# A change to a kernel

A Trainium2 kernel in raw Bass. Each change is traced through the code before it is run; then its result is given, and at the end why.

## The inputs

From the reference program:

~~~python
kernel_name = 'mk_xattn_ffn_d1_seqx_r2_62bb82'
~~~

The reference program's inputs, by name, type and shape:

~~~text
x: float32 [2, 2048, 512]
ctx_1024: float32 [2, 128, 512]
L0_xattn_Wq: float32 [512, 512]
L0_xattn_Wkv: float32 [512, 1024]
L0_ffn_w_gate: float32 [1536, 512]
L0_ffn_w_up: float32 [1536, 512]
L0_ffn_w_down: float32 [512, 1536]
~~~

## The kernel

This version passes the check below. Parts that the changes do not touch are left out, as marked.

~~~python
from contextlib import ExitStack
import concourse.bass as bass
from concourse import mybir
P = 128
B, S, D = 2, 2048, 512
KV = 128
I = 1536
T = B * S
EPS = 1e-5
QMAX = 32767.0
TINY = 1e-12
BLK = 32
# ... lines 13 to 15 left out
OC = I // P
UPG = OC // 2
# ... lines 18 to 20 left out
NBLK = OC * D // BLK
# ... lines 22 to 27 left out
W_BANK = (0, 1, 2, 3, 4, 5, 6, 2, 3, 4, 5, 6)
W_ORDER = (2, 3, 0, 1, 7, 8, 4, 5, 6, 9, 10, 11)
W_EARLY = 2
W_LAST = 9
# ... lines 32 to 34 left out
def low_count(c):
    return W_ORDER.index(c) + 1
# ... lines 37 to 73 left out
    after, part_of, part_after, ring = {}, {t: 28 + t for t in range(4)}, {}, []
# ... lines 75 to 94 left out
def need(eng, sem, value):
    if isinstance(value, int) and value <= 0:
        return
    eng.wait_ge(sem, value)
def build(nc, x, ctx_in, wq_in, wkv_in, wg_in, wu_in, wd_in, out):
# ... lines 100 to 108 left out
    with ExitStack() as stack:
        def sem(name):
            return stack.enter_context(nc.semaphore(name))
        big = stack.enter_context(nc.sbuf_tensor("big", [P, 51200], F32))
# ... lines 113 to 129 left out
        wd_prep = part(HT0 + 2048, 6144).bitcast(F16).rearrange("p (l c n) -> p l c n", l=2, c=OC)
# ... lines 131 to 139 left out
        WD = part(U0, 6144).bitcast(F16).rearrange("p (l c n) -> p l c n", l=2, c=OC)
# ... lines 141 to 238 left out
        wt_mm, wt_hi, wt_lo, wd_st = sem("wt_mm"), sem("wt_hi"), sem("wt_lo"), sem("wd_st")
# ... lines 240 to 242 left out
        col_max, col_all = sem("col_max"), sem("col_all")
        xinv_d, hq_d, hhi_d, hlo_d = sem("xinv_d"), sem("hq_d"), sem("hhi_d"), sem("hlo_d")
        g_mm, g_ev, g_mx = sem("g_mm"), sem("g_ev"), sem("g_mx")
        g_st = [sem("g_st0"), sem("g_st1")]
        u_mm, u_ev, u_mx = sem("u_mm"), sem("u_ev"), sem("u_mx")
        u_st = [sem("u_st0"), sem("u_st1")]
        sign_ev = sem("sign_ev")
        sign_st = [sem("sign_st0"), sem("sign_st1")]
        g_ld = [sem(f"g_ld{j}") for j in range(N_LD)]
        ginv_d, qact_d, qdve_d, abs_d, sig_d, r_d, a_mx = (sem(n) for n in ("ginv_d", "qact_d", "qdve_d", "abs_d",
                                                                         "sig_d", "r_d", "a_mx"))
        p_st = [sem(f"p_st{k}") for k in range(4)]
        p_ld = [sem(f"p_ld{k}") for k in range(4)]
        sinv_d, bact_d, bdve_d = sem("sinv_d"), sem("bact_d"), sem("bdve_d")
        uinv_d, ra_d, o_mx = sem("uinv_d"), sem("ra_d"), sem("o_mx")
        c_ld = [sem(f"c_ld{x}") for x in range(8)]
        sign_ld = [sem(f"sign_ld{s}") for s in range(3)]
        us_d, hold_st, held_last = sem("us_d"), sem("hold_st"), sem("held_last")
        sgn_ld = [sem(f"sgn_ld{s}") for s in range(4)]
        sgn_d, pr_d, ph_d = sem("sgn_d"), sem("pr_d"), sem("ph_d")
        d1_mm, d1_ev, d1_use = sem("d1_mm"), sem("d1_ev"), sem("d1_use")
        d1_st = sem("d1_st")
        d1_ld = [sem("d1_ld0"), sem("d1_ld1")]
        last_ld = sem("last_ld")
        it_ld = [sem(f"it_ld{s}") for s in range(RING)]
        uq_d, oq_d, ohi_d, olo_d = sem("uq_d"), sem("oq_d"), sem("ohi_d"), sem("olo_d")
        so_d, rho_d = sem("so_d"), sem("rho_d")
        dn_mm, sn_mm, first_mm, fin_d = sem("dn_mm"), sem("sn_mm"), sem("first_mm"), sem("fin_d")
        x2_ld = [sem("x2_ld0"), sem("x2_ld1")]
        out_st = [sem("out_st0"), sem("out_st1")]
        block = stack.enter_context(nc.Block())
        def batch(g):
            return g // GPB
        def steps(n):
            return range((3 * n + 1) // 2, (3 * n + 4) // 2)
        def signs_given(n):
            m = n - B_UNIT - 2
            return 0 if m < 0 else min(2 * m if m <= 6 else 12 + 3 * (m - 6), NS)
        def held(n):
            return (p_st + [hold_st, held_last])[n - STAY]
        def held_stored(eng, n):
            eng.wait_ge(held(n), 16 if n >= STAY + 4 else 16 * (PARKED // 4) + 16)
        def h_turned(eng, g):
            eng.wait_ge((wd_turned, wu_turned)[g % 2], 16 * TI * ((g + 1) // 2))
        def slot_free(eng, c):
            eng.wait_ge(o_mx, c + 1)
            if c % 2 == 0:
                eng.wait_ge(ph_d, c // 2 + 1)
        def d1_stored(eng, m):
            eng.wait_ge(d1_st, 16 * m + 16)
        @block.sync
        def _(sp):
            sp.dma_start(ctx_sb, ctx_in.rearrange("b s d -> s b d")).then_inc(ctx_ld, 16)
            sp.dma_start(wq, wq_in.rearrange("(k p) n -> p k n", p=P)).then_inc(wq_ld, 16)
            sp.dma_start(wkv[:, :, 0:D], wkv_in.rearrange("(k p) n -> p k n", p=P)[:, :, 0:D]).then_inc(wk_ld, 16)
            sp.dma_start(wkv[:, :, D:2 * D], wkv_in.rearrange("(k p) n -> p k n", p=P)[:, :, D:2 * D]).then_inc(wv_ld, 16)
            for g in range(NG):
                sp.dma_start(X[:, g].rearrange("p i d -> p (i d)"), x_v[g // GPB, g % GPB]).then_inc(x_ld[g], 16)
                if 1 <= g < 3:
                    g = g - 1
                    c = slice(g * OC // 2, (g + 1) * OC // 2)
                    sp.dma_start(WN.rearrange("p (c d) -> p c d", c=OC)[:, c],
                                 wg_in.rearrange("(c p) d -> p c d", p=P)[:, c]).then_inc(wg_ld[g], 16)
            with nc.sync.Fori(0, NG) as g:
                sp.wait_ge(x2_d_s, TI * g + TI)
                sp.dma_start(x2_d[g], X[:, g].rearrange("p i d -> p (i d)")).then_inc(x2_st, 16)
            def turn_up_weights(l, k):
                sp.dma_start(WU[:, l, k].rearrange("p (c o) -> p c o", c=OC), W_NAT[:, l, k * I:(k + 1) * I],
                             transpose=True).then_inc(wu_turned, 16)
            def turn_down_weights(l, h):
                sp.dma_start(wd_prep[:, l, :, h * P:(h + 1) * P], W_NAT[:, l, h * I:(h + 1) * I],
                             transpose=True).then_inc(wd_turned, 16)
            def turn_half(u):
                g = u // 2 + 1
                turned = hx[:, g % 2].rearrange("p (k i t) -> p k i t", k=KC, i=TI)
                if u % 2 == 0:
                    sp.wait_ge(hq_d, KC + g)
                    need(sp, hlo_d, KC + g - 2 if g > 2 else 0)
                for i in range(u % 2 * 2, u % 2 * 2 + 2):
                    sp.dma_start(turned[:, :, i], hq[:, g % 2, i * D:(i + 1) * D],
# ... lines 323 to 329 stand in the diff
                    if g == 4 and n >= 2:
                        turn_up_weights(0, n - 2)
                        turn_up_weights(1, n - 2)
                    if g == 6 and 2 <= n:
                        sp.wait_ge(wt_lo, 2 * OC + 3 * n - 3)
                        turn_down_weights(0, n - 2)
                        turn_down_weights(1, n - 2)
                    sp.wait_ge(g_ev, g * UPG + n + 1)
                    sp.dma_start(gate_d[g * UPG + n], gate_out[:, n % 2]).then_inc(g_st[n % 2], 16)
                    sp.wait_ge(sign_ev, g * UPG + n + 1)
                    sp.dma_start(sign_d[g * UPG + n], (sign_early if g < 3 else sign_late)[:, n % 2]).then_inc(sign_st[n % 2], 16)
                    if g * UPG + n < 2 * (NG - 1):
                        turn_half(g * UPG + n)
            for g in range(4):
                park_gate(g)
            sp.wait_ge(wt_lo, 2 * OC)
            sp.dma_start(WN.rearrange("p (h n) -> p h n", h=KC),
                         wd_in.rearrange("(h p) n -> p h n", p=P)).then_inc(wn_ld[2], 16)
            for g in range(4, NG - 1):
                park_gate(g)
            sp.wait_ge(wd_turned, 16 * (2 * KC + H_EVEN))
            sp.dma_start(wd_d, wd_prep.rearrange("p l c n -> p (l c n)")).then_inc(wd_st, 16)
            def fetch_gate(i):
                need(sp, g_ld[(i - 6) % N_LD], 16 * ((i - 6) // N_LD))
                sp.dma_start(place(i), gate_d[tile_of(i)]).then_inc(g_ld[(i - 6) % N_LD], 16)
            def park_sign(n):
                sp.wait_ge(sign_ev, n + 1)
                sp.dma_start(sign_d[n], sign_late[:, n % 2]).then_inc(sign_st[n % 2], 16)
            for s in range(2):
                sp.wait_ge(g_st[s], 16 * STAY // 2)
            for i in range(6, 9):
                fetch_gate(i)
            for n in range(STAY, STAY + 3):
                park_sign(n)
            sp.wait_ge(wd_st, 16)
            for i in range(9, 12):
                fetch_gate(i)
            park_sign(STAY + 3)
            for i in range(12, 15):
                fetch_gate(i)
            for n in range(STAY + 4, NU):
                park_sign(n)
            sp.wait_ge(g_mx, STAY)
            fetch_gate(15)
            sp.wait_ge(g_mm, NU)
            for i in range(17, KEPT):
                fetch_gate(i)
            for s in range(2):
                sp.wait_ge(sign_st[s], 16 * NU // 2)
            fetch_gate(16)
            def refill(i):
                x = BENCH[i - KEPT]
                later = [j for j in range(i + 1, NU) if j >= KEPT and BENCH[j - KEPT] == x]
                if later:
                    sp.wait_ge(p_st[(i - KEPT) % 4], 16 * ((i - KEPT) // 4) + 16)
                    fetch_gate(later[0])
            def first_gates(n):
                for i in range(KEPT, NU):
                    x = BENCH[i - KEPT]
                    if x not in BENCH[:i - KEPT] and n == (30 if x == 8 else UPG * (x // 2 + 1) + 1):
                        sp.wait_ge(u_mm, UPG * (x // 2 + 1))
                        fetch_gate(i)
            def park_product(i):
                sp.wait_ge(a_mx, i + 1)
                k = i - KEPT
                need(sp, p_st[k % 4], 16 * (k // 4))
                sp.dma_start(prod_d[k], place(i)).then_inc(p_st[k % 4], 16)
            def park_up(n):
                sp.wait_ge(u_ev, n + 1)
                sp.dma_start(up_d[n], up_place(n)).then_inc(held(n) if n >= STAY else u_st[n % 2], 16)
            def fetch_product(k):
                x = BACK[k]
                if k == 0 or 10 <= k < 12:
                    sp.wait_ge(u_mm, UPG * (x // 2 + 1))
                else:
                    q = TURN.index(KEPT + BACK.index(x)) if x in BACK[:k] else TURN.index(KEPT + max(
                        j for j in range(len(BENCH)) if BENCH[j] == x))
                    sp.wait_ge((bact_d, bdve_d)[q % 2], q // 2 + 1)
                sp.wait_ge(p_st[k % 4], 16 * (k // 4) + 16)
                need(sp, p_ld[k % 4], 16 * (k // 4))
# ... lines 410 to 454 left out
            wd_v = wd_d.rearrange("p (l c n) -> p l c n", l=2, c=OC)
# ... lines 456 to 608 left out
        def _(pe):
# ... lines 610 to 653 left out
                need(pe, xt_ev, n - 1)
                for k in range(KC):
                    mm = turn(ps[:, n % 2, k * P:(k + 1) * P], X[:, n // TI, n % TI, k * P:(k + 1) * P])
                mm.then_inc(xt_mm, 1)
            def scores(n):
                g, i = n // TI, n % TI
                if i == 0:
                    need(pe, exp_d, TI * (g - 1))
                pe.wait_ge(xt_ev, n + 1)
                for k in range(KC):
                    mm = nc.tensor.matmul(ps[:, 2 + g % 2, i * P:(i + 1) * P], xTs[:, n % 2, k], M[:, k, batch(g)],
                                          start=(k == 0), stop=(k == KC - 1))
                mm.then_inc(sc_mm, 1)
            def turn_p(g):
                need(pe, pt_ev, g)
                for i in range(TI):
                    pe.wait_ge(exp_d, TI * g + i + 1)
                    mm = turn(ps[:, 4, i * P:(i + 1) * P], Pe[:, i])
                mm.then_inc(pt_mm, 1)
            def attend(n):
                pe.wait_ge(pt_ev, n // TI + 1)
                need(pe, x2_d_s, n - 1)
                mm = nc.tensor.matmul(ps[:, 5 + n % 2], PTs[:, n // TI % 2, n % TI], V[:, batch(n // TI)],
                                      start=True, stop=True)
                mm.then_inc(av_mm, 1)
            def turn_h(n):
                need(pe, ht_ev, n)
                pe.wait_ge(h2_d, n + 1)
                for k in range(KC):
                    mm = turn(ps[:, 7, k * P:(k + 1) * P], H[:, 0, n, k * P:(k + 1) * P])
                mm.then_inc(ht_mm, 1)
            def turn_weights(c):
                bank = W_BANK[c]
                pe.wait_ge(w_deq, (2 * c + 4) // 3)
                if bank == 4 and c < 5:
                    pe.wait_ge(pt_ev, NG)
                if bank > 4 and c < 7:
                    pe.wait_ge(x2_d_s, NT + bank - 6)
                if bank in W_BANK[:c]:
                    pe.wait_ge(wt_lo, low_count(W_BANK.index(bank)))
                for k in range(KC):
                    mm = turn(ps[:, bank, k * P:(k + 1) * P], WN[:, c * D + k * P:c * D + (k + 1) * P])
                mm.then_inc(wt_mm, 1)
            turn_x(0)
            pe.wait_ge(pro_ev, 12)
            for n in range(W_SLOT + W_LAST):
                if n + 1 < NT:
                    turn_x(n + 1)
                if n % TI == 2 and TI <= n < NT + TI:
                    turn_p(n // TI - 1)
                if n < NT:
                    scores(n)
                if PV_LAG <= n < NT + PV_LAG:
                    attend(n - PV_LAG)
                if W_SLOT <= n < W_SLOT + W_LAST:
                    if n == W_SLOT:
                        pe.wait_ge(xt_ev, NT)
                        pe.wait_ge(exp_d, NT)
                    turn_weights(n - W_SLOT)
                if H_LAG <= n < TI + H_LAG:
                    turn_h(n - H_LAG)
            def keep_warm(count, square, width, bank):
                for _ in range(count):
                    nc.tensor.matmul(ps[0:width, bank, 0:width], square, square, start=True, stop=True)
            keep_warm(4, ident, P, 7)
            pe.wait_ge(col_max, 2)
            nc.tensor.transpose(ps[0:1, 7, 0:P], col["hmx"], ident).then_inc(ht_mm, 1)
            pe.wait_ge(ht_ev, TI + 1)
            nc.tensor.transpose(col["hall"], h_row, ident[0:1, 0:1]).then_inc(col_all, 1)
            def unit(w, g, n, done):
                for j in range(2):
                    o = (2 * n + j) * P
                    for k in range(KC):
                        if done is g_mm and isinstance(g, int) and g + n + j == 0:
                            pe.wait_ge(hlo_d, k + 1)
                        for a, b in ((0, 0), (1, 0), (0, 1)):
                            mm = nc.tensor.matmul(ps[:, 2 * (n % 2) + j], w[:, a, k, o:o + P], XT[:, g, b, k],
                                                  start=(k == 0 and a + b == 0), stop=(k == KC - 1 and b == 1))
                mm.then_inc(done, 1)
            def product(w, g, mm_sem, ev_sem):
                for n in range(UPG):
                    need(pe, ev_sem, g * UPG + n - 1)
# ... lines 736 to 743 stand in the diff
                product(WG, g, g_mm, g_ev)
            gate(0)
            with nc.tensor.Fori(1, NG) as g:
                gate(g)
            pe.wait_ge(wu_turned, 16 * (2 * KC + H_ODD))
            def raise_unit(g, n):
                b = 2 * ((n + 2) % 4)
                for j in range(2):
                    o = (2 * (n % UPG) + j) * P
                    for k in range(KC):
                        for a, c in ((0, 0), (1, 0), (0, 1)):
                            mm = nc.tensor.matmul(ps[:, b + j], WU[:, a, k, o:o + P], XT[:, g, c, k],
                                                  start=(k == 0 and a + c == 0), stop=(k == KC - 1 and c == 1))
                mm.then_inc(u_mm, 1)
            for n in range(2 * UPG):
                if 2 <= n < 4:
                    pe.wait_ge(g_ev, NU - 4 + n + 1)
                need(pe, u_ev, n - 3)
                raise_unit(n // UPG, n)
            with nc.tensor.Fori(1, NG // 2) as t:
                for n in range(2 * UPG):
                    pe.wait_ge(u_ev, 2 * UPG * t + n - 3)
                    raise_unit(2 * t + n // UPG, n)
            def first_pass(j):
                b0 = 4 * (j % 2)
                need(pe, d1_ev, 2 * j - 2)
                for n in range(UPG):
                    t = UPG * j + n
                    if j == 0:
                        pe.wait_ge(wd_ld[n], 16)
                    pe.wait_ge(ph_d, t + 1)
                    for i in range(TI):
                        for c in range(2):
                            for b in range(2):
                                mm = nc.tensor.matmul(ps[:, b0 + i], halves[:, PART[t], c * 512 + i * P:c * 512 + i * P + P],
                                                      WD[:, b, 2 * n + c], start=(n == 0 and c + b == 0),
                                                      stop=(n == UPG - 1 and c + b == 2))
                        if n == UPG - 1 and i % 2:
                            mm.then_inc(d1_mm, 1)
            def down_whole(j):
                need(pe, fin_d, 4 * j - 2)
                if j == 0:
                    pe.wait_ge(d1_ev, 6)
                for n in range(UPG):
                    q = UPG * j + n
                    pe.wait_ge(ohi_d, q + 1)
                    pe.wait_ge(olo_d, q + 1)
                    for i in range(TI):
                        for c in range(2):
                            at = slice(c * 512 + i * P, c * 512 + i * P + P)
                            for a, b in ((0, 0), (0, 1), (1, 0)):
                                o = Qf[:, HALF[whole(q)], at] if a else hi_place(q)[:, at]
                                mm = nc.tensor.matmul(ps[:, i], o, WD[:, b, 2 * n + c], start=(n == 0 and c + a + b == 0),
                                                      stop=(n == UPG - 1 and c + a == 2))
                        if n == UPG - 1 and i % 2:
                            mm.then_inc(dn_mm, 1)
                    if q == 0:
                        mm.then_inc(first_mm, 1)
            def down_split(j):
                need(pe, fin_d, 4 * j)
                if j == 0:
                    pe.wait_ge(d1_ev, 2 * len(SPLIT))
                if j + 1 == len(SPLIT):
                    pe.wait_ge(rho_d, NS)
                    for i in range(TI):
                        for n in range(UPG):
                            for c in range(2):
                                at = slice(c * 512 + i * P, c * 512 + i * P + P)
                                mm = nc.tensor.matmul(ps[:, 4 + i], halves[:, PART[UPG * j + n], at], WD[:, 0, 2 * n + c],
                                                      start=(n == 0 and c == 0), stop=(n == UPG - 1 and c == 1))
                        mm.then_inc(sn_mm, 1)
                    return
                for n in range(UPG):
                    t = UPG * j + n
                    pe.wait_ge(rho_d, t + 1)
                    for i in range(TI):
                        for c in range(2):
                            at = slice(c * 512 + i * P, c * 512 + i * P + P)
                            mm = nc.tensor.matmul(ps[:, 4 + i], halves[:, PART[t], at], WD[:, 0, 2 * n + c],
                                                  start=(n == 0 and c == 0), stop=(n == UPG - 1 and c == 1))
# ... lines 824 to 834 left out
        def _(act):
# ... lines 836 to 878 left out
                                     bias=negm[:, n:n + 1]).then_inc(late_d, 1)
            def scale_late(n):
                act.wait_ge(rs2_d, NG)
                act.wait_ge(late_d, TI)
                act.wait_ge(hcol_d, NT // 2 + 2)
                nc.scalar.activation(H[:, NG - 1, n % TI], H[:, NG - 1, n % TI], ACT.Copy,
                                     scale=rs2[:, n:n + 1]).then_inc(late_d, 1)
            def take_hT(n):
                act.wait_ge(ht_mm, n + 1)
                t = n * P
                copy(first_h[:, :, t:t + P], ps[:, 7].rearrange("p (k t) -> p k t", k=KC)).then_inc(ht_ev, 1)
            def weights_hi(c, bank):
                act.wait_ge(wt_mm, c + 1)
                copy(WG[:, 0, :, c * P:(c + 1) * P], ps[:, bank].rearrange("p (k o) -> p k o", k=KC)).then_inc(wt_hi, 1)
            def natural_hi(m, c):
                if c == 0:
                    act.wait_ge(w_deq, 8 + 8 * m)
                    if m == 2:
                        act.wait_ge(wu_turned, 16 * (2 * KC + H_ODD))
                    else:
                        act.wait_ge(hq_d, KC + NG - 1)
                copy(natural(0, m, c), WN[:, c * D:(c + 1) * D].rearrange("p (k o) -> p k o", k=KC)).then_inc(wt_hi, 1)
            take_xT(0)
            for n in range(W_SLOT + W_LAST + 1):
                if n + 1 < NT:
                    take_xT(n + 1)
                if H_LAG < n <= TI + H_LAG:
                    take_hT(n - H_LAG - 1)
                if n % TI == 1 and TI <= n < NT + TI:
                    for i in (2, 3):
                        exps(n - 1 - TI + i)
                if X2_LAG < n <= NT + X2_LAG:
                    spread(n - X2_LAG - 1)
                    for i in LATE_AT.get(n, ()):
                        centre(NT - TI + i)
                if W_SLOT < n <= W_SLOT + W_LAST:
                    weights_hi(n - W_SLOT - 1, W_BANK[n - W_SLOT - 1])
                if n % TI == 0 and TI <= n < NT + TI:
                    for i in (0, 1):
                        exps(n - TI + i)
                if n % TI == 2 and TI <= n < NT + TI:
                    take_pT(n // TI - 1)
            act.wait_ge(xinv_d, 1)
            for k in range(KC):
                nc.scalar.activation(hq[:, 0, k * 512:(k + 1) * 512], first_h[:, k], ACT.Copy,
                                     scale=col["xinv"]).then_inc(hq_d, 1)
            def h_int(g):
                if g == 2:
                    act.wait_ge(hlo_d, KC)
                if g > 2:
                    h_turned(act, g - 2)
                if g + 1 == NG:
                    act.wait_ge(late_d, 2 * TI)
                nc.scalar.activation(hq[:, g % 2], H[:, g].rearrange("p i d -> p (i d)"), ACT.Copy,
                                     scale=col["xinv"]).then_inc(hq_d, 1)
            h_int(1)
            for n in range(NT - TI, NT):
                scale_late(n)
            def take_gate(g, turned=None):
                for n in range(UPG):
                    kept = isinstance(g, int) and g * UPG + n >= STAY
                    dst = shelf[:, SHELF[n]] if kept else gate_out[:, n % 2]
                    act.wait_ge(g_mm, g * UPG + n + 1)
                    if not kept:
                        need(act, g_mx, g * UPG + n - 1)
                    elif n == 0:
                        act.wait_ge(wd_turned, 16 * (2 * KC + H_EVEN))
                    if not kept and not (isinstance(g, int) and g == 0 and n < 2):
                        act.wait_ge(g_st[n % 2], 16 * (g * (UPG // 2) + n // 2))
                    copy(dst, ps[:, 2 * (n % 2):2 * (n % 2) + 2].rearrange("p b w -> p (b w)")).then_inc(g_ev, 1)
                    u = g * UPG + n if isinstance(g, int) else NU
                    if u % 2 and u < 2 * NG - 3:
                        h_int((u + 3) // 2)
                    if turned is not None:
                        for c in (range(2 * n, 2 * n + 2) if turned == 1 else range(3 * n, min(3 * n + 3, OC))):
                            natural_hi(turned, c)
                    act.wait_ge(g_ev, g * UPG + n + 1)
                    if not (isinstance(g, int) and g == 0 and n < 2):
                        act.wait_ge(sign_st[n % 2], 16 * (g * (UPG // 2) + n // 2))
                    early = u < 3 * UPG
# ... lines 959 to 966 stand in the diff
            take_gate(3, 1)
            with nc.scalar.Fori(4, 6) as g:
                take_gate(g)
            take_gate(6, 2)
            take_gate(7)
            def take_up(n):
                b = 2 * ((n + 2) % 4)
                act.wait_ge(u_mm, n + 1)
                if n < STAY:
                    need(act, u_mx, n - 1)
                    need(act, u_st[n % 2], 8 * (n - n % 2))
                else:
                    q = TURN.index(KEPT + BACK.index(HOLD[n - STAY]))
                    act.wait_ge((bact_d, bdve_d)[q % 2], q // 2 + 1)
                copy(up_place(n), ps[:, b:b + 2].rearrange("p b w -> p (b w)")).then_inc(u_ev, 1)
            def gate_ready(i):
                if i >= 6:
                    act.wait_ge(g_ld[(i - 6) % N_LD], 16 * ((i - 6) // N_LD) + 16)
            def gate_int(i):
                gate_ready(i)
                need(act, sig_d, i - 1)
                nc.scalar.activation(g_int[:, i % 2], place(i), ACT.Copy, scale=col["ginv"]).then_inc(qact_d, 1)
            def gate_abs(i):
                gate_ready(i)
                need(act, a_mx, i - 1)
                nc.scalar.activation(g_abs[:, i % 2], place(i), ACT.Abs, scale=col["ginv"]).then_inc(abs_d, 1)
            def sigmoid(i):
                if i % 3 == 0:
                    act.wait_ge(qact_d, i // 3 + 1)
                else:
                    act.wait_ge(qdve_d, 2 * (i // 3) + i % 3)
                act.wait_ge(abs_d, i + 1)
                nc.scalar.activation(place(i), g_int[:, i % 2], ACT.Sigmoid, scale=col["gsc"]).then_inc(sig_d, 1)
            def settle(q):
                i = TURN[q]
                if KEPT <= i < KEPT + PARKED:
                    act.wait_ge(p_ld[(i - KEPT) % 4], 16 * ((i - KEPT) // 4) + 16)
                if q >= 2:
                    d = TURN.index((q - 2) // 2)
                    act.wait_ge((bact_d, bdve_d)[d % 2], d // 2 + 1)
                nc.scalar.activation(Q[:, half_of(q)], turned_from(i), ACT.Copy, scale=col["sinv"]).then_inc(bact_d, 1)
            act.wait_ge(ginv_d, 1)
            for n in range(NU):
                if n < A_UNITS:
                    for i in steps(n):
                        if i % 3 == 0:
                            gate_int(i)
                        gate_abs(i)
                        sigmoid(i)
                if n == B_UNIT:
                    act.wait_ge(sinv_d, 1)
                if B_UNIT <= n < B_UNIT + 8:
                    for q in range(6 * (n - B_UNIT), 6 * (n - B_UNIT) + 6, 2):
                        settle(q)
                take_up(n)
            act.wait_ge(uinv_d, 1)
            for s in range(2):
                act.wait_ge(u_st[s], 16 * STAY // 2)
            def up_int(c):
                if c in LOADS:
                    l = LOADS.index(c)
                    act.wait_ge(c_ld[l % 8], 16 * (l // 8) + 16)
                need(act, o_mx, c - 3)
                nc.scalar.activation(r_int[:, c % 4], seat(c), ACT.Abs if c % 2 else ACT.Copy,
                                     scale=col["uinv"]).then_inc(ra_d, 1)
            def product_hi(t):
                act.wait_ge(pr_d, t + 1)
                if t in PART_AFTER:
                    slot_free(act, PART_AFTER[t])
                nc.scalar.activation(halves[:, PART[t]], seat(2 * t), ACT.Copy, scale=D1_SCALE).then_inc(ph_d, 1)
            def take_d1(m):
                act.wait_ge(d1_mm, m + 1)
                if m:
                    d1_stored(act, m - 1)
                b = 4 * (m // 2 % 2) + 2 * (m % 2)
                copy(d1_stage(m), ps[:, b:b + 2].rearrange("p b w -> p (b w)")).then_inc(d1_ev, 1)
                act.wait_ge(d1_ev, m + 1)
                nc.scalar.dma_start(d1_d[m // 2, m % 2], d1_stage(m)).then_inc(d1_st, 16)
            up_int(0)
            for t in range(NS):
# ... lines 1047 to 1079 left out
        def _(dve):
# ... lines 1081 to 1168 left out
            def weights_lo(c):
                dve.wait_ge(wt_hi, c + 1)
                hi, lo = (WG[:, l, :, c * P:(c + 1) * P] for l in range(2))
                nc.vector.tensor_tensor(lo, ps[:, W_BANK[c]].rearrange("p (k o) -> p k o", k=KC), hi,
                                        ALU.subtract).then_inc(wt_lo, 1)
            def natural_lo(m, c):
                dve.wait_ge(wt_hi, m * OC + c + 1)
                if m == 2 and c == 0:
                    dve.wait_ge(wu_turned, 16 * (2 * KC + H_ODD))
                nc.vector.tensor_tensor(natural(1, m, c), WN[:, c * D:(c + 1) * D].rearrange("p (k o) -> p k o", k=KC),
                                        natural(0, m, c), ALU.subtract).then_inc(wt_lo, 1)
            dve.wait_ge(pro_ev, 6)
            linked(nc.vector.tensor_reduce(wmean, wqT, AX.X, ALU.add))
            scalar2(wmean, wmean, -1.0 / D, 1.0)
            for m in range(KC):
                last = nc.vector.tensor_scalar(wqT[:, m], wqT[:, m], wmean[:, m:m + 1], None, ALU.add)
            last.then_inc(pro_c, 1)
            for g in range(2):
                for i in range(TI):
                    stats1(TI * g + i)
                var1(g)
                linked(block_max(g, 2, wg_ld[g]))
            for n in range(NT + H_LAG + 2):
                if n % TI == 0 and TI <= n < NT + TI:
                    score_max(n // TI - 1)
                if X2_LAG <= n < NT + X2_LAG:
                    residual(n - X2_LAG)
                if n + 2 * TI < NT:
                    stats1(n + 2 * TI)
                    if n % TI == TI - 1:
                        var1(n // TI + 2)
                if X2_LAG <= n < NT + X2_LAG:
                    mean2(n - X2_LAG)
                if n % TI == 1 and X2_LAG + TI < n <= NT + X2_LAG + 1:
                    var2((n - 1 - X2_LAG) // TI - 1)
                if n == 0:
                    block_scales(0)
                if n == 1:
                    common_scale(0, 0)
                if W_SLOT + 4 <= n < W_SLOT + 4 + W_EARLY:
                    weights_lo(W_ORDER[n - W_SLOT - 4])
                for i in LATE_AT.get(n - 1, ()):
                    h_max(NT - TI + i)
                if H_LAG + 1 < n <= NT - 3 * TI + H_LAG + 1:
                    h_max(n - H_LAG - 2)
                if n in PAIR_AT:
                    h_max(PAIR_AT[n])
            def quant_scale(scale, inv, tmp, rec, whole, factor):
                scalar2(col[tmp], col[whole], factor, 1.0 / QMAX)
                scalar2(col[scale], col[tmp], TINY, None, ALU.max, ALU.bypass)
                linked(nc.vector.reciprocal(col[rec], col[scale]))
                return nc.vector.tensor_scalar(col[inv], col[rec], factor, None, ALU.mult)
            dve.wait_ge(hcol_d, NT // 2 + 2)
            dve.wait_ge(rs2_d, NG)
            linked(nc.vector.tensor_tensor(hcol[:, NT // 2 - 2:], hcol[:, NT // 2 - 2:], rs2[:, NT - TI:], ALU.mult))
            nc.vector.tensor_reduce(col["hmx"], hcol, AX.X, ALU.max).then_inc(col_max, 1)
            dve.wait_ge(ht_mm, TI + 1)
            linked(nc.vector.tensor_reduce(col["fin"][0:1], ps[0:1, 7, 0:P], AX.X, ALU.max))
            nc.vector.tensor_copy(h_row, col["fin"][0:1].to_broadcast([1, P])).then_inc(ht_ev, 1)
            for c in W_ORDER[W_EARLY:W_EARLY + 2]:
                weights_lo(c)
            dve.wait_ge(col_all, 2)
            quant_scale("xs", "xinv", "gt", "grc", "hall", 1.0).then_inc(xinv_d, 1)
            dve.wait_ge(x2_st, 16 * NG)
            for k in range(KC):
                src, hi, lo = hq[:, 0, k * 512:(k + 1) * 512], XT[:, 0, 0, k], XT[:, 0, 1, k]
                dve.wait_ge(hq_d, k + 1)
                nc.vector.tensor_copy(hi, src).then_inc(hhi_d, 1)
                dve.wait_ge(hhi_d, k + 1)
                nc.vector.tensor_tensor(lo, src, hi, ALU.subtract).then_inc(hlo_d, 1)
            for c in W_ORDER[W_EARLY + 2:W_LAST]:
                weights_lo(c)
            def split_h(g):
                hi, lo = (XT[:, g, l].rearrange("p k t -> p (k t)") for l in range(2))
                h_turned(dve, g)
                nc.vector.tensor_copy(hi, hx[:, g % 2]).then_inc(hhi_d, 1)
                dve.wait_ge(hhi_d, g + KC)
                nc.vector.tensor_tensor(lo, hx[:, g % 2], hi, ALU.subtract).then_inc(hlo_d, 1)
            scalar2(col["fg"], col["xs"], col["pw0"], 1.0)
            def gate_max(g, turned=None, units=range(UPG)):
                for n in units:
                    dve.wait_ge(g_ev, g * UPG + n + 1)
                    kept = isinstance(g, int) and g * UPG + n >= STAY
# ... lines 1252 to 1259 stand in the diff
                        for c in (range(2 * n, 2 * n + 2) if turned == 1 else range(3 * n, min(3 * n + 3, OC))):
                            natural_lo(turned, c)
            gate_max(0)
            gate_max(1, units=range(2))
            linked(block_max(0, 1, wn_ld[1]))
            block_scales(1)
            common_scale(1, 2)
            gate_max(1, units=range(2, UPG))
            gate_max(2)
            gate_max(3, 1)
            gate_max(4, units=range(2))
            linked(block_max(0, 1, wn_ld[2]))
            block_scales(2)
            common_scale(2, 3)
            gate_max(4, units=range(2, UPG))
            gate_max(5)
            gate_max(6, 2)
            gate_max(7)
            dve.wait_ge(g_mx, NU)
            nc.vector.tensor_reduce(col["gmx"], gcol, AX.X, ALU.max).then_inc(col_max, 1)
            dve.wait_ge(col_all, 5)
            quant_scale("gsc", "ginv", "gt", "grc", "gall", col["fg"]).then_inc(ginv_d, 1)
            scalar2(col["fu"], col["xs"], col["pw1"], 1.0)
            def up_max(n):
                dve.wait_ge(u_ev, n + 1)
                nc.vector.tensor_reduce(ucol[:, n:n + 1], up_place(n), AX.X, ALU.max,
                                        apply_absolute_value=True).then_inc(u_mx, 1)
            def gate_int(i):
                if i >= 6:
                    dve.wait_ge(g_ld[(i - 6) % N_LD], 16 * ((i - 6) // N_LD) + 16)
                need(dve, sig_d, i - 1)
                nc.vector.tensor_scalar(g_int[:, i % 2], place(i), col["ginv"], None, ALU.mult).then_inc(qdve_d, 1)
            def sig_int(i):
                dve.wait_ge(sig_d, i + 1)
                need(dve, a_mx, i - 1)
                nc.vector.tensor_scalar(s_int[:, i % 2], place(i), 65536.0, 65535.0, ALU.mult, ALU.min).then_inc(r_d, 1)
            def gate_product(i):
                dve.wait_ge(abs_d, i + 1)
                dve.wait_ge(r_d, i + 1)
                s = i % 2
                nc.vector.tensor_tensor_reduce(place(i), g_abs[:, s], s_int[:, s], 1.0, scol[:, s:s + 1],
                                               ALU.mult, ALU.max, scol[:, s:s + 1]).then_inc(a_mx, 1)
            def settle(q):
                i = TURN[q]
                if KEPT <= i < KEPT + PARKED:
                    dve.wait_ge(p_ld[(i - KEPT) % 4], 16 * ((i - KEPT) // 4) + 16)
                if q >= 2:
                    d = TURN.index((q - 2) // 2)
                    dve.wait_ge((bact_d, bdve_d)[d % 2], d // 2 + 1)
                nc.vector.tensor_scalar(Q[:, half_of(q)], turned_from(i), col["sinv"], None, ALU.mult).then_inc(bdve_d, 1)
            def give_sign(t):
                h = HALF[split(t)]
                q = TURN.index((split(t) + 6) % NU)
                dve.wait_ge((bact_d, bdve_d)[q % 2], q // 2 + 1)
                dve.wait_ge(sgn_ld[t % 4], 16 * (t // 4) + 16)
                nc.vector.tensor_tensor(Q[:, h], Q[:, h], sgn_in[:, t % 4], ALU.mult).then_inc(sgn_d, 1)
            dve.wait_ge(ginv_d, 1)
            for n in range(NU):
                if n < A_UNITS:
                    for i in steps(n):
                        if (i + 1) % 3 and i + 1 < NU:
                            gate_int(i + 1)
                        sig_int(i)
                        gate_product(i)
                if n == B_UNIT:
                    dve.wait_ge(a_mx, NU)
                    nc.vector.tensor_reduce(col["smx"], scol, AX.X, ALU.max).then_inc(col_max, 1)
                    scalar2(col["su"], col["gsc"], 1.0 / 65536.0, 1.0)
                    dve.wait_ge(col_all, 6)
                    quant_scale("ssc", "sinv", "st", "src", "sall", col["su"]).then_inc(sinv_d, 1)
                    dve.wait_ge(sinv_d, 1)
                if B_UNIT <= n < B_UNIT + 8:
                    for q in range(6 * (n - B_UNIT) + 1, 6 * (n - B_UNIT) + 6, 2):
                        settle(q)
                if n + 4 >= NU:
                    up_max(n)
                if n >= B_UNIT:
                    for t in range(signs_given(n), min(signs_given(n + 1), LATE_SIGNS)):
                        give_sign(t)
                if n + 4 < NU:
# ... lines 1340 to 1461 left out
~~~

## The check

Each version is built for the chip and then run in the instruction-level simulator with its race detector on. The run must end, and the outputs must be finite and agree with the reference within bounds. A version can fail by a data race, a semaphore race, a deadlock, NaN or inf, wrong values, a read of memory that it has not written, or a refusal by the build. The simulator fills memory that was never written with NaN and refuses most reads of bytes that still belong to an earlier tile.

## Change 1, to the kernel above

~~~diff
--- before.py
+++ after.py
@@ -323,7 +323,7 @@
                                  transpose=True).then_inc((wd_turned, wu_turned)[g % 2], 16)
             def park_gate(g):
                 for n in range(UPG):
-                    if g == 0 and n == 3:
+                    if g == 0 and n == 4:
                         sp.wait_ge(wt_lo, OC)
                         sp.dma_start(WN.rearrange("p (c d) -> p c d", c=OC),
                                      wu_in.rearrange("(c p) d -> p c d", p=P)).then_inc(wn_ld[1], 16)
@@ -736,8 +736,8 @@
                     if isinstance(g, int) and g == 0 and ev_sem is g_ev:
                         pe.wait_ge(wt_lo, (low_count(1), low_count(8), low_count(8), low_count(8), low_count(9), OC)[n])
                     unit(w, g, n, mm_sem)
-                    if isinstance(g, int) and g == 0 and ev_sem is g_ev and n < OC - W_LAST:
-                        turn_weights(W_LAST + n)
+                    if isinstance(g, int) and g == 0 and ev_sem is g_ev and 1 <= n <= OC - W_LAST:
+                        turn_weights(W_LAST + n - 1)
             def gate(g):
                 if not (isinstance(g, int) and g == 0):
                     pe.wait_ge(hlo_d, g + KC)
@@ -959,8 +959,8 @@
                     if u < 2 or u == 3 * UPG:
                         act.wait_ge(hq_d, KC + 1 if early else KC + NG - 1)
                     nc.scalar.activation((sign_early if early else sign_late)[:, n % 2], dst, ACT.Sign).then_inc(sign_ev, 1)
-                    if u < OC - W_LAST:
-                        weights_hi(W_LAST + u, W_BANK[W_LAST + u])
+                    if 1 <= u <= OC - W_LAST:
+                        weights_hi(W_LAST + u - 1, W_BANK[W_LAST + u - 1])
             take_gate(0)
             for g in range(1, 3):
                 take_gate(g)
@@ -1252,8 +1252,8 @@
                     nc.vector.tensor_reduce(gcol[:, bass.ds(g * UPG + n, 1)], shelf[:, SHELF[n]] if kept else gate_out[:, n % 2],
                                             AX.X, ALU.max, apply_absolute_value=True).then_inc(g_mx, 1)
                     u = g * UPG + n if isinstance(g, int) else NU
-                    if u < OC - W_LAST:
-                        weights_lo(W_LAST + u)
+                    if 1 <= u <= OC - W_LAST:
+                        weights_lo(W_LAST + u - 1)
                     if u % 2 and 3 <= u < 2 * NG:
                         split_h(u // 2)
                     if turned is not None:
~~~

### Trace

1. The hunks, in order.
- Hunk 1 (sync): the wait `wt_lo >= OC` and the load of `wu_in` into `WN` (increments `wn_ld[1]`) move from parked unit 3 to parked unit 4 of group 0.
- Hunk 2 (PE): `turn_weights(9..11)` moves from after units 0, 1, 2 to after units 1, 2, 3. It reads `WN`, writes PSUM banks 4, 5, 6, increments `wt_mm`, and carries waits on `w_deq` and `wt_lo`.
- Hunk 3 (ACT): `weights_hi(9..11)` moves from u = 0, 1, 2 to u = 1, 2, 3. It reads banks 4, 5, 6, writes `WG[:, 0]`, and increments `wt_hi`.
- Hunk 4 (DVE): `weights_lo(9..11)` moves in the same way. It writes `WG[:, 1]` and increments `wt_lo`.

2. Indices. `W_LAST` is 9 and `OC - W_LAST` is 3. `1 <= n <= 3` with `W_LAST + n - 1` gives chunks 9, 10, 11 on each of the three engines. `W_BANK[9..11]` = 4, 5, 6. Gate units use banks `2 * (n % 2) + j`, that is 0 to 3, so no turned bank coincides with a unit's bank. No chunk is lost or doubled. For groups above 0, PE is guarded by `g == 0`. On ACT and DVE, u is at least 6 or is `NU`, so both conditions are false.

3. Does hunk 1 deadlock? Sync at n = 4 needs `wt_lo` = 12, which is `weights_lo(11)` on DVE at u = 3.
- DVE at u = 3 needs `g_ev >= 4` and `wt_hi >= 12`.
- ACT issues `weights_hi(11)` at u = 3 after copy 3, which needs `g_st[1] >= 16`. That is the store of unit 1, issued by sync at n = 1.
- Sign 3 on ACT needs `sign_st[1] >= 16`, also issued at n = 1.
- `wt_mm >= 12` comes from PE's turn after unit 3.

Nothing in that chain needs sync's n = 4. The load still follows all twelve turns of `WN`, because `wt_lo` = 12 implies them. The hunk closes.

4. Does PE hang? Unit 4 waits for `low_count(9)`. `W_ORDER.index(9)` is 9, so the value is 10. This is `weights_lo(9)` at DVE u = 1, fed by ACT u = 1 and by PE's turn after unit 1. Unit 5 waits for 12, reached at DVE u = 3, which needs only unit 3's evacuation and the turn after unit 3. Both come before unit 5 in PE order. No cycle appears.

5. Which waits left with the moved turns? `turn_weights` holds `if bank in W_BANK[:c]: pe.wait_ge(wt_lo, low_count(W_BANK.index(bank)))`. With `W_ORDER` = (2, 3, 0, 1, 7, 8, 4, 5, 6, 9, 10, 11):
- c = 9: bank 4, first index 4, `wt_lo >= 7`.
- c = 10: bank 5, first index 5, `wt_lo >= 8`.
- c = 11: bank 6, first index 6, `wt_lo >= 9`.

These also order the low-half writes of `WG` for chunks 4, 5 and 6 before any later PE instruction.

6. What does each unit read? `unit` has `o = (2 * n + j) * P` and `w[:, a, k, o:o + P]` with a = 0 and 1, so unit n reads both halves of chunks 2n and 2n + 1. The `wt_lo` count needed is:
- unit 0, chunks 0, 1: 4
- unit 1, chunks 2, 3: 2
- unit 2, chunks 4, 5: 8
- unit 3, chunks 6, 7: 9
- unit 4, chunks 8, 9: 10
- unit 5, chunks 10, 11: 12

The tuple `(low_count(1), low_count(8), low_count(8), low_count(8), low_count(9), OC)` gives only 4, 6, 6, 6, 10, 12.

7. Before the change, the order was unit 0, turn 9 (7), unit 1, turn 10 (8), unit 2, turn 11 (9), unit 3. Unit 2 had 8 and unit 3 had 9, exactly what step 6 asks.
After the change, the order is unit 0, unit 1 (6), turn 9 (7), unit 2, turn 10 (8), unit 3, turn 11 (9), unit 4. Unit 2 starts with 7 where 8 is needed. Unit 3 starts with 8 where 9 is needed.

8. Could another wait carry the missing order for unit 2?
- `need(pe, ev_sem, g * UPG + n - 1)` is `g_ev >= 1`. That is ACT's copy 0, which waits only for `g_mm >= 1`. Its `g_mx` value is -1, so `need` returns, and `g_st` is skipped for n < 2.
- The `hlo_d` waits in `unit` reach 4. DVE issues `weights_lo` for `W_ORDER[W_EARLY + 2:W_LAST]` = 7, 8, 4, 5, 6 after those increments, so they do not cover chunk 5.
- `w_deq` has its producer left out. Turn 9 asks for (2*9+4)//3 = 7, the dequantisation of `WN`; nothing printed ties it to DVE's low halves.

Nothing printed orders `weights_lo(5)` before unit 2's read of `WG[:, 1, :, 5*P:6*P]`.

9. The same test for unit 3. It waits for `g_ev >= 2`, which is ACT copy 1, again with no `g_mx` wait (value 0) and no `g_st` wait. ACT's `h_int(2)` waits for `hlo_d` only and comes after that copy. Turn 10 gives `wt_lo >= 8`, yet chunk 6's low half is increment 9. That read is unordered too.

10. Does timing hide it in values? Units 0 and 1 take 24 matmuls of 512 columns each, about 216 ns apiece by the Trainium skill's TensorE page, so about 10 us in total. The five DVE subtractions are likely finished by then, and the numbers probably come out right. The skill's overview also says that engines run in parallel and synchronise only through semaphores, so a likely duration is no order. With the race detector on, the missing edge counts.

11. High halves: `weights_lo(8)` waited for `wt_hi >= 9`, so `wt_lo >= 6` already orders high chunks 0 to 8. Chunks 9 to 11 stay covered by the waits of 10 and 12. Banks 5 and 6 are rewritten only after turns 10 and 11 wait for 8 and 9, so no bank conflict arises. Moving instructions brings no new operand form.

12. Weighing: no deadlock, no wrong count, no illegal operand. The moved turns took with them the waits that covered the low halves of chunks 5 and 6. The first fault expected is PE reading `WG` chunk 5's low half in unit 2 unordered with DVE's write; unit 3 with chunk 6 follows. The forecast is a data race on SBUF.

Verdict before the run: it fails with a data race (chance of passing: 5 in 100).

### Result

The version failed with a data race.

~~~text
RaceCondition: Single-core race (core 0)
READ(big) without proper synchronization with prior op WRITE(big) which is DVE instruction #241, but this READ is only synchronized with DVE instructions through #240.
Prior Instruction I-6627 : DVE TensorTensor wait:S[wt_hi]>=6 out=[dt.float16@big_set+72320:[[102400, 128], [1536, 4], [1, 128]]] in=[dt.float32@ps_set+2560:[[4096, 128], [1, 512]], dt.float16@big_set+66176:[[102400, 128], [1536, 4], [1, 128]]] op=AluOpType.subtract  update:S[wt_lo]++1
Current Instruction I-2064 :  PE Matmult out=[dt.float32@ps_set+512:[[4096, 128], [1, 512]]] in=[dt.float16@big_set:[[102400, 128], [1, 512]], dt.float16@big_set+72320:[[102400, 128], [1, 128]]] start_tensor_calc=False stop_tensor_calc=False tile_size=(128, 128) tile_position=(0, 0) 
  F
~~~

## Trying a fix

Steps 6 to 8 found this fault. DVE #241, waiting for `wt_hi` >= 6, is `weights_lo(5)`; PE is synchronized through #240, `weights_lo(4)`. Offset 72320 is chunk 5's low half, read by unit 2 into bank 1. Step 9 names its twin; both need their tuple entries raised.

~~~diff
--- before.py
+++ after.py
@@ -735,5 +735,5 @@
                     need(pe, ev_sem, g * UPG + n - 1)
                     if isinstance(g, int) and g == 0 and ev_sem is g_ev:
-                        pe.wait_ge(wt_lo, (low_count(1), low_count(8), low_count(8), low_count(8), low_count(9), OC)[n])
+                        pe.wait_ge(wt_lo, (low_count(1), low_count(8), low_count(5), low_count(6), low_count(9), OC)[n])
                     unit(w, g, n, mm_sem)
                     if isinstance(g, int) and g == 0 and ev_sem is g_ev and 1 <= n <= OC - W_LAST:
~~~

The tuple now gives 4, 6, 8, 9, 10, 12, which meets every count in step 6. Counts 8 and 9 come from low halves that DVE issues before `gate_max(0)`, from chunks turned before the gate units, so they wait for nothing in units 2 or 3 and add no cycle. The remaining risk is a second race hidden by the first, perhaps in left-out lines or around the later `WN` load; the printed waits show none. Chance of passing: 92 in 100.

The patched version passed the check.

The run confirms that the edited entries remove the reported race and that no other fault shows with the moved turns and load in place; the patched version was not run on a chip. The patch cures the fault: units 2 and 3 now wait for 8 and 9, exactly what they read. It gives up no part of the change. The entry for unit 3 was not tested alone.

## Why change 1 failed

The deciding rule is that each read must be ordered behind the write of every chunk it reads. The Trainium skill's architecture overview says that engines order only through semaphores and that unsynchronised access is a real hazard, so the chip lacks this order too. Whether it would read stale bytes depends on timing, which was not measured on a chip.

Before the change the bank-reuse waits of turns 10 and 11, made for PSUM, stood ahead of units 2 and 3 and happened to supply the counts that the table lacked.

The trace in hindsight. The forecast was right. Steps 6 and 7 decided it. Step 8's doubt over the left-out `w_deq` producer is settled for this read, since the checker found no other order. Step 9's second fault was never reached by a run; the patched version does not have it, because `low_count(6)` is 9. Step 10's guess that the values would probably come out right was not tested. The absence of a hang claimed in steps 3 and 4 fits the patched version, which ends with the moved turns and the moved load in place.

To carry over. When a block is moved later on an engine, list the semaphore values that its waits gave to the instructions it used to precede, and recount for each of them whether the waits that still stand ahead of it, its own or earlier ones, order it after every access that it must follow.
